# A change to a kernel

A Trainium2 kernel in raw Bass. Each change is traced through the code before it is run; then its result is given, and at the end why.

## The inputs

From the reference program:

~~~python
kernel_name = 'mk_conv_seq_d2_conv_nchw256_7ca1c2'
~~~

The reference program's inputs, by name, type and shape:

~~~text
x: float32 [4, 256, 64, 64]
L0_conv_w1: float32 [16, 256]
L0_conv_b1: float32 [16]
L1_conv_weights: float32 [256, 256, 3, 3]
L1_conv_gamma: float32 [256]
L1_conv_beta: float32 [256]
~~~

## The kernel

This version passes the check below.

~~~python
from contextlib import ExitStack
import numpy as np
import concourse.bass as bass
from concourse import mybir
F32 = mybir.dt.float32
F32R = mybir.dt.float32r
BF16 = mybir.dt.bfloat16
I16 = mybir.dt.int16
ALU = mybir.AluOpType
ACT = mybir.ActivationFunctionType
AX = mybir.AxisListType
ds = bass.ds
NB, C, H, W = 4, 256, 64, 64
N = H * W
CT = C // 128
KF = 16
SPLIT_A = (1, 1, 2, 2, 1, 3)
SPLIT_B = (1, 2, 1, 2, 3, 1)
KE = KF * len(SPLIT_A)
KS = KE + 3
MT = N // 128
QC = 256
QT = QC // 128
CH = N // QC
GM = 4
G = MT // GM
RP = 4
SC = 512
SCN = QT * N // SC
SL = N // 512
XQ = 4
DEN = 10.0
EPS = 1e-5
TAPS = 9
PW = W + 2
RC = 8
NRC = H // RC
def items_of(parts):
    out = []
    for g in range(G):
        if "spread" in parts and g < G - 1:
            out += [(g, "xt", 0), (g, "xt", 1)]
        if "border" in parts and g == G - 1:
            out += [(g, "xt", 0), (g, "xt", 1)]
        if g == 1 and "last" not in parts:
            out += [(g, "shift", 0)]
        if g == 1:
            out += [(g, "back", 0)]
        if "project" in parts and g in (2, 5):
            out += [(g, "project", 0)]
        if "scan" in parts:
            out += [(g, "scan", 0), (g, "scan", 1)]
    return {(g, kind, k): n % 2 for n, (g, kind, k) in enumerate(out)}
def walk(eng, chunk):
    with eng.Fori(0, NB - 1) as b:
        chunk(b, 0, ("scan", "spread"))
        with eng.Fori(1, 3) as j:
            chunk(b, j, ("scan",))
        with eng.Fori(3, 3 + SL // 2) as j:
            chunk(b, j, ("scan", "project"))
        with eng.Fori(3 + SL // 2, CH - 2) as j:
            chunk(b, j, ("scan",))
        chunk(b, CH - 2, ("scan", "scan_next"))
        chunk(b, CH - 1, ("scan", "scan_next", "border"))
    chunk(NB - 1, 0, ("scan", "spread"))
    with eng.Fori(1, CH - 2) as j:
        chunk(NB - 1, j, ("scan",))
    chunk(NB - 1, CH - 2, ())
    chunk(NB - 1, CH - 1, ("last",))
def attention(nc, x, w1r, cols, ident, x2d):
    with ExitStack() as ctx:
        def sb(name, shape, dt):
            return ctx.enter_context(nc.sbuf_tensor(name, shape, dt))
        def ps(name, shape, dt=F32):
            return ctx.enter_context(nc.psum_tensor(name, shape, dt))
        def sem(name):
            return ctx.enter_context(nc.semaphore(name))
        xn = sb("xn", [128, CT, N], F32)
        xh = sb("xh", [128, MT, C + 2], F32R)
        xl = sb("xl", [128, MT, C], F32R)
        A = sb("A", [128, N], BF16)
        Bq = sb("Bq", [128, N], BF16)
        An = sb("An", [128, N], BF16)
        Bn = sb("Bn", [128, N], BF16)
        P = sb("P", [128, 2, GM * QC], F32)
        Ph = sb("Ph", [128, RP, GM, QC], F32R)
        Pl = sb("Pl", [128, RP, GM, QC], F32R)
        w1s = sb("w1s", [128, CT, 128], F32)
        col = sb("col", [128, 8], F32)
        idf = sb("idf", [128, 128], F32)
        idb = sb("idb", [128, 128], BF16)
        Fp = sb("Fp", [128, 512], F32)
        f1 = sb("f1", [128, 512], BF16)
        f2 = sb("f2", [128, 512], BF16)
        ta = sb("ta", [128, 512], F32)
        tb = sb("tb", [128, 512], F32)
        pm = sb("pm", [128, SCN], F32)
        negm = sb("negm", [128, QT], F32)
        ms = sb("ms", [128, 3 * QT], BF16)
        mr = sb("mr", [128, 2, QT], F32)
        mrow = sb("mrow", [3 * QT, 128], BF16)
        rd = sb("rd", [128, QT], F32)
        xs = sb("xs", [128, QT, C], F32)
        x2t = sb("x2t", [128, QT, C], F32)
        x2s = sb("x2s", [128, CT, QC], F32)
        pe2 = [ps(f"pe2_{k}", [128, GM * QC]) for k in range(2)]
        acc = [ps(f"acc_{i}", [128, 512]) for i in range(QT)]
        misc = [ps(f"misc_{k}", [128, 512]) for k in range(2)]
        const_in = sem("const_in")
        idb_done = sem("idb_done")
        fill_done = sem("fill_done")
        x_in = [sem(f"x_in{k}") for k in range(XQ)]
        f_filled = sem("f_filled")
        f_copied = sem("f_copied")
        split_step = sem("split_step")
        ab_done = sem("ab_done")
        border_done = sem("border_done")
        scan_filled = sem("scan_filled")
        scan_reduced = sem("scan_reduced")
        neg_done = sem("neg_done")
        ms_step = sem("ms_step")
        ms_done = sem("ms_done")
        m_filled = sem("m_filled")
        m_copied = sem("m_copied")
        m_stored = sem("m_stored")
        xt_filled = sem("xt_filled")
        xh_done = sem("xh_done")
        xl_done = sem("xl_done")
        e_done = sem("e_done")
        ph_done = sem("ph_done")
        pl_done = sem("pl_done")
        av_done = sem("av_done")
        acc_done = sem("acc_done")
        rd_done = sem("rd_done")
        evac_done = sem("evac_done")
        xs_done = sem("xs_done")
        back_filled = sem("back_filled")
        back_copied = sem("back_copied")
        x2_stored = sem("x2_stored")
        block = ctx.enter_context(nc.Block())
        @block.sync
        def _(sp):
            sp.dma_start(w1s[:], w1r.rearrange("(t p) k -> p t k", p=128)).then_inc(const_in, 16)
            sp.dma_start(col[:], cols).then_inc(const_in, 16)
            sp.dma_start(idf[:], ident).then_inc(const_in, 16)
            def load_x(at):
                batch = x[ds(at, C * N)].rearrange("(t p n) -> p t n", p=128, n=N)
                for k in range(XQ):
                    sp.dma_start(xn[:, :, k * (N // XQ):(k + 1) * (N // XQ)],
                                 batch[:, :, k * (N // XQ):(k + 1) * (N // XQ)]).then_inc(x_in[k], 16)
            def store_shift(due, dst):
                sp.wait_ge(m_copied, due)
                sp.dma_start(dst, mrow[:, :]).then_inc(m_stored, 16)
            def store_x2(due, at):
                sp.wait_ge(back_copied, due)
                sp.dma_start(x2d[ds(at, C * QC)].rearrange("(p n) -> p n", p=128),
                             x2s[:, :, :].rearrange("p c n -> p (c n)")).then_inc(x2_stored, 16)
            load_x(0)
            store_shift(1, Bn[KE:KS, 0:QC].rearrange("k (i c) -> k i c", i=QT))
            def ahead(value):
                return value if isinstance(value, int) else sp.snap(value)
            def chunk(b, j, parts):
                t = b * CH + j
                shift_due, back_due, x2_at = ahead(t + 2), ahead(t + 1), ahead(t * (C * QC))
                if "border" in parts:
                    dst = Bn[KE:KS, 0:QC]
                else:
                    dst = Bq[KE:KS, ds(ahead((j + 1) * QC), QC)] if "last" not in parts else None
                if "spread" in parts and not isinstance(b, int):
                    spread_due, x_at = ahead((b + 1) * (MT // 2)), ahead((b + 1) * (C * N))
                if "last" not in parts:
                    store_shift(shift_due, dst.rearrange("k (i c) -> k i c", i=QT))
                store_x2(back_due, x2_at)
                if "spread" in parts and not isinstance(b, int):
                    sp.wait_ge(xt_filled, spread_due)
                    load_x(x_at)
            walk(sp, chunk)
            store_x2(NB * CH + 1, NB * CH * C * QC)
            sp.wait_ge(x2_stored, 16 * (NB * CH + 1) + 1)
        @block.tensor
        def _(pe):
            pe.wait_ge(const_in, 48)
            pe.wait_ge(idb_done, 1)
            held = {0: None, 1: None}
            def take(bank):
                if held[bank]:
                    pe.wait_ge(*held[bank])
            def project(s, sl, bank, b=None):
                if isinstance(sl, int):
                    pe.wait_ge(x_in[sl * XQ // SL], 16)
                take(bank)
                for c in range(CT):
                    mm = pe.matmul(misc[bank][:], w1s[:, c, :], xn[:, c, ds(sl * 512, 512)],
                                   start=c == 0, stop=c == CT - 1)
                mm.then_inc(f_filled, 1)
                held[bank] = (f_copied, s + 1)
            def scan(T, i, q0, bank, a, bq):
                take(bank)
                mc = i % (N // SC)
                pe.matmul(misc[bank][:], a[0:KE, ds(q0 + (i // (N // SC)) * 128, 128)],
                          bq[0:KE, mc * SC:(mc + 1) * SC], start=True, stop=True).then_inc(scan_filled, 1)
                held[bank] = (scan_reduced, T * SCN + i + 1)
            def shift(T, bank):
                pe.wait_ge(ms_done, T + 1)
                take(bank)
                pe.transpose(misc[bank][0:3 * QT, 0:64].bitcast(BF16), ms[:, :], idb[:, :]).then_inc(m_filled, 1)
                held[bank] = (m_copied, T + 1)
            def back(t, bank):
                pe.wait_ge(evac_done, t * 2 + 2)
                take(bank)
                for c in range(CT):
                    for i in range(QT):
                        mm = pe.transpose(misc[bank][:, c * QC + i * 128:c * QC + (i + 1) * 128],
                                          x2t[:, i, c * 128:(c + 1) * 128], idf[:, :])
                mm.then_inc(back_filled, 1)
                held[bank] = (back_copied, t + 1)
            def spread(b, k, bank):
                take(bank)
                for h in range(2):
                    for c in range(CT):
                        m = 2 * k + h
                        mm = pe.transpose(misc[bank][:, h * C + c * 128:h * C + (c + 1) * 128],
                                          xn[:, c, m * 128:(m + 1) * 128], idf[:, :])
                mm.then_inc(xt_filled, 1)
                held[bank] = (xl_done, b * (MT // 2) + k + 1)
            def energy(g, c0):
                for k in range(GM):
                    m = g * GM + k
                    mm = pe.matmul(pe2[g % 2][:, k * QC:(k + 1) * QC], A[0:KS, m * 128:(m + 1) * 128],
                                   Bq[0:KS, ds(c0, QC)], start=True, stop=True)
                mm.then_inc(e_done, 1)
            def attend(t, g):
                pe.wait_ge(pl_done, t * G + (g + 1))
                for i in range(QT):
                    if g == 0:
                        pe.wait_ge(evac_done, t * 2 + (i + 1))
                    for k in range(GM):
                        m = g * GM + k
                        first, last = g == 0 and k == 0, g == G - 1 and k == GM - 1
                        ph = Ph[:, g % RP, k, i * 128:(i + 1) * 128]
                        pl = Pl[:, g % RP, k, i * 128:(i + 1) * 128]
                        pe.matmul(acc[i][:, 0:C + 2], ph, xh[:, m, :], start=first, stop=False)
                        pe.matmul(acc[i][:, 0:C], ph, xl[:, m, :], start=False, stop=False)
                        mm = pe.matmul(acc[i][:, 0:C + 2], pl, xh[:, m, :], start=False, stop=last)
                        if last and i < QT - 1:
                            mm.then_inc(acc_done, 1)
                        if k == GM - 1 and i == QT - 1:
                            mm.then_inc(av_done, 1)
            for s in range(SL):
                project(s, s, (s + 1) % 2)
            pe.wait_ge(ab_done, 2 * SL)
            for i in range(SCN):
                scan(0, i, 0, (i + 1) % 2, An, Bn)
            shift(0, 1)
            pe.wait_ge(fill_done, 1)
            spread(0, 0, 0)
            spread(0, 1, 1)
            for i in range(SCN):
                scan(1, i, QC, i % 2, An, Bn)
            pe.wait_ge(border_done, 2)
            energy(0, 0)
            energy(1, 0)
            def chunk(b, j, parts):
                t = b * CH + j
                bank = items_of(parts)
                if "last" in parts:
                    held[0], held[1] = (m_copied, t + 1), (back_copied, t)
                else:
                    for k in range(2):
                        held[k] = (scan_reduced, (t + 1) * SCN + (SCN - 1 + k))
                for g in range(G):
                    if "last" not in parts or g < G - 2:
                        pe.wait_ge(ph_done, t * G + (g + 1))
                        if g < G - 2:
                            energy(g + 2, j * QC)
                        else:
                            if g == G - 2:
                                pe.wait_ge(m_stored, (t + 2) * 16)
                            if "border" in parts and g == G - 2:
                                pe.wait_ge(border_done, (b + 2) * 2)
                            energy(g + 2 - G, 0 if "border" in parts else (j + 1) * QC)
                    for (g_, kind, k), bk in bank.items():
                        if g_ != g:
                            continue
                        if kind == "xt":
                            if "border" in parts:
                                for q in range(XQ):
                                    pe.wait_ge(x_in[q], (b + 2) * 16)
                                spread(b + 1, k, bk)
                            else:
                                spread(b, 2 * (g + 1) + k, bk)
                        elif kind == "shift":
                            shift(t + 1, bk)
                        elif kind == "back":
                            back(t, bk)
                        elif kind == "project":
                            sl = (j - 3) * 2 + (0 if g == 2 else 1)
                            for q in range(XQ):
                                pe.wait_ge(x_in[q], (b + 2) * 16)
                            project((b + 1) * SL + sl, sl, bk)
                        elif "scan_next" in parts:
                            scan(t + 2, 2 * g + k, (j - (CH - 2)) * QC, bk, An, Bn)
                        else:
                            scan(t + 2, 2 * g + k, (j + 2) * QC, bk, A, Bq)
                    if "spread" in parts:
                        pe.wait_ge(xl_done, b * (MT // 2) + 2 * (g + 1))
                    attend(t, g)
            walk(pe, chunk)
            held[0], held[1] = (back_copied, NB * CH), None
            back(NB * CH, 0)
        @block.scalar
        def _(act):
            def exps(q, g):
                act.wait_ge(e_done, q + 1)
                if not (isinstance(q, int) and q < 2):
                    act.wait_ge(pl_done, q - 1)
                nc.scalar.activation(P[:, g % 2, :], pe2[g % 2][:], ACT.Exp)
                if not (isinstance(q, int) and q < 2):
                    act.wait_ge(av_done, q - 1)
                nc.scalar.activation(Ph[:, g % RP, :, :].rearrange("p k n -> p (k n)"), pe2[g % 2][:],
                                     ACT.Exp).then_inc(ph_done, 1)
            def project(s, bank):
                act.wait_ge(f_filled, s + 1)
                act.wait_ge(ab_done, s * 2)
                nc.scalar.activation(Fp[0:KS, :], misc[bank][0:KS, :], ACT.Identity,
                                     bias=col[0:KS, 0:1]).then_inc(f_copied, 1)
            def spread(b, k, bank, seen):
                act.wait_ge(xt_filled, b * (MT // 2) + k + 1)
                act.wait_ge(xs_done, seen + 1)
                nc.scalar.copy(xh[:, 2 * k:2 * k + 2, 0:C],
                               misc[bank][:].rearrange("p (m c) -> p m c", m=2)).then_inc(xh_done, 1)
            def back(t, bank):
                act.wait_ge(back_filled, t + 1)
                act.wait_ge(x2_stored, t * 16 + 1)
                nc.scalar.copy(x2s[:, :, :].rearrange("p c n -> p (c n)"), misc[bank][:]).then_inc(back_copied, 1)
            act.wait_ge(const_in, 48)
            for s in range(SL):
                project(s, (s + 1) % 2)
            for k in range(2):
                spread(0, k, k, 0)
            for g in range(2):
                exps(g, g)
            def chunk(b, j, parts):
                t = b * CH + j
                bank = items_of(parts)
                for g in range(G):
                    if "last" not in parts or g < G - 2:
                        exps(t * G + (g + 2), (g + 2) % G)
                    for (g_, kind, k), bk in bank.items():
                        if g_ != g:
                            continue
                        if kind == "xt":
                            if "border" in parts:
                                spread(b + 1, k, bk, b * CH + 2)
                            else:
                                spread(b, 2 * (g + 1) + k, bk, b * CH)
                        elif kind == "back":
                            back(t, bk)
                        elif kind == "project":
                            project((b + 1) * SL + ((j - 3) * 2 + (0 if g == 2 else 1)), bk)
            walk(act, chunk)
            back(NB * CH, 0)
        @block.vector
        def _(dve):
            dve.wait_ge(const_in, 48)
            nc.vector.memset(x2t[:], 0.0).then_inc(evac_done, 2)
            nc.vector.tensor_copy(idb[:], idf[:]).then_inc(idb_done, 1)
            def split(s, sl):
                dve.wait_ge(f_copied, s + 1)
                nc.vector.tensor_copy(f1[0:KS, :], Fp[0:KS, :]).then_inc(split_step, 1)
                dve.wait_ge(split_step, s * 4 + 1)
                nc.vector.scalar_tensor_tensor(f2[0:KS, :], f1[0:KS, :], -1.0, Fp[0:KS, :],
                                               ALU.mult, ALU.add).then_inc(split_step, 1)
                nc.vector.scalar_tensor_tensor(ta[0:KS, :], f1[0:KS, :], col[0:KS, 1:2], Fp[0:KS, :],
                                               ALU.mult, ALU.add).then_inc(split_step, 1)
                nc.vector.scalar_tensor_tensor(tb[0:KS, :], f1[0:KS, :], col[0:KS, 3:4], Fp[0:KS, :],
                                               ALU.mult, ALU.add).then_inc(split_step, 1)
                dve.wait_ge(split_step, s * 4 + 4)
                nc.vector.scalar_tensor_tensor(An[0:KS, ds(sl * 512, 512)], f2[0:KS, :], col[0:KS, 2:3],
                                               ta[0:KS, :], ALU.mult, ALU.add).then_inc(ab_done, 1)
                nc.vector.scalar_tensor_tensor(Bn[0:KS, ds(sl * 512, 512)], f2[0:KS, :], col[0:KS, 4:5],
                                               tb[0:KS, :], ALU.mult, ALU.add).then_inc(ab_done, 1)
            def scan(T, i, bank):
                dve.wait_ge(scan_filled, T * SCN + (i + 1))
                nc.vector.tensor_reduce(pm[:, i:i + 1], misc[bank][:], AX.X, ALU.max).then_inc(scan_reduced, 1)
                per = N // SC
                if i % per == per - 1:
                    h = i // per
                    dve.wait_ge(scan_reduced, T * SCN + (i + 1))
                    dve.wait_ge(ms_done, T)
                    nc.vector.tensor_reduce(negm[:, h:h + 1], pm[:, h * per:(h + 1) * per], AX.X, ALU.max,
                                            negate=True).then_inc(neg_done, 1)
            def shift(T, bank):
                dve.wait_ge(m_filled, T + 1)
                dve.wait_ge(m_stored, T * 16)
                nc.vector.tensor_copy(mrow[:, :], misc[bank][0:3 * QT, 0:64].bitcast(BF16)).then_inc(m_copied, 1)
            def border(b, t):
                dve.wait_ge(ab_done, (b + 1) * (2 * SL))
                dve.wait_ge(m_stored, (t + 1) * 16)
                nc.vector.tensor_copy(A[0:KS, :], An[0:KS, :]).then_inc(border_done, 1)
                nc.vector.tensor_copy(Bq[0:KS, :], Bn[0:KS, :]).then_inc(border_done, 1)
            def spread(b, k, bank):
                dve.wait_ge(xh_done, b * (MT // 2) + k + 1)
                nc.vector.tensor_tensor(xl[:, 2 * k:2 * k + 2, :], misc[bank][:].rearrange("p (m c) -> p m c", m=2),
                                        xh[:, 2 * k:2 * k + 2, 0:C].bitcast(F32), ALU.subtract).then_inc(xl_done, 1)
            def lower(q, g):
                dve.wait_ge(ph_done, q + 1)
                nc.vector.tensor_tensor(Pl[:, g % RP, :, :].rearrange("p k n -> p (k n)"), P[:, g % 2, :],
                                        Ph[:, g % RP, :, :].rearrange("p k n -> p (k n)").bitcast(F32),
                                        ALU.subtract).then_inc(pl_done, 1)
            def evacuate(t, i):
                if i < QT - 1:
                    dve.wait_ge(acc_done, t + 1)
                else:
                    dve.wait_ge(av_done, t * G + (G + 2))
                nc.vector.reciprocal(rd[:, i:i + 1], acc[i][:, C:C + 1]).then_inc(rd_done, 1)
                dve.wait_ge(rd_done, t * 2 + (i + 1))
                dve.wait_ge(xs_done, t + 2)
                dve.wait_ge(back_filled, t + 1)
                nc.vector.scalar_tensor_tensor(x2t[:, i, :], acc[i][:, 0:C], rd[:, i:i + 1], xs[:, i, :],
                                               ALU.mult, ALU.add).then_inc(evac_done, 1)
            for s in range(SL):
                split(s, s)
            for i in range(SCN):
                scan(0, i, (i + 1) % 2)
            shift(0, 1)
            for k in range(2):
                spread(0, k, k)
            border(0, 0)
            for i in range(SCN):
                scan(1, i, i % 2)
            lower(0, 0)
            def chunk(b, j, parts):
                t = b * CH + j
                bank = items_of(parts)
                for g in range(G):
                    for (g_, kind, k), bk in bank.items():
                        if g_ != g:
                            continue
                        if kind == "xt":
                            if "border" in parts:
                                spread(b + 1, k, bk)
                            else:
                                spread(b, 2 * (g + 1) + k, bk)
                        elif kind == "shift":
                            shift(t + 1, bk)
                        elif kind == "scan":
                            scan(t + 2, 2 * g + k, bk)
                    if "project" in parts and g in (3, 6):
                        sl = (j - 3) * 2 + (0 if g == 3 else 1)
                        split((b + 1) * SL + sl, sl)
                    if "last" not in parts or g < G - 1:
                        lower(t * G + (g + 1), (g + 1) % G)
                    if "border" in parts and g == G - 3:
                        dve.wait_ge(e_done, (t + 1) * G)
                        border(b + 1, t + 1)
                    if g == G - 1:
                        for i in range(QT):
                            evacuate(t, i)
            walk(dve, chunk)
        @block.gpsimd
        def _(pool):
            nc.gpsimd.memset(xh[:, :, C:C + 2].bitcast(F32), DEN).then_inc(fill_done, 1)
            pool.wait_ge(fill_done, 1)
            nc.gpsimd.memset(mr[:], 0.0).then_inc(av_done, 2)
            nc.gpsimd.memset(xs[:], 0.0).then_inc(xs_done, 1)
            nc.gpsimd.memset(x2s[:], 0.0).then_inc(x2_stored, 1)
            pool.wait_ge(av_done, 2)
            def parts_of_max(T):
                pool.wait_ge(neg_done, T * QT + QT)
                pool.wait_ge(m_filled, T)
                nc.gpsimd.tensor_tensor(ms[:, 0:QT], negm[:], mr[:, 1, :], ALU.add).then_inc(ms_step, 1)
                pool.wait_ge(ms_step, T * 3 + 1)
                nc.gpsimd.tensor_tensor(mr[:, 0, :], negm[:], ms[:, 0:QT], ALU.subtract).then_inc(ms_step, 1)
                pool.wait_ge(ms_step, T * 3 + 2)
                nc.gpsimd.tensor_tensor(ms[:, QT:2 * QT], mr[:, 0, :], mr[:, 1, :], ALU.add).then_inc(ms_step, 1)
                pool.wait_ge(ms_step, T * 3 + 3)
                nc.gpsimd.tensor_tensor(ms[:, 2 * QT:3 * QT], mr[:, 0, :], ms[:, QT:2 * QT],
                                        ALU.subtract).then_inc(ms_done, 1)
            parts_of_max(0)
            def chunk(b, j, parts):
                t = b * CH + j
                if "last" not in parts:
                    parts_of_max(t + 1)
                pool.wait_ge(evac_done, t * 2 + 2)
                if "spread" in parts:
                    pool.wait_ge(xl_done, b * (MT // 2) + 2)
                else:
                    pool.wait_ge(xl_done, (b + 1) * (MT // 2))
                nc.gpsimd.tensor_tensor(xs[:], xh[:, ds(j * QT, QT), 0:C].bitcast(F32),
                                        xl[:, ds(j * QT, QT), :].bitcast(F32), ALU.add).then_inc(xs_done, 1)
            walk(pool, chunk)
def convolution(nc, wn, wt, gb, x2d, out):
    SLOT = (0, 1, 2, 0)
    LAST = (1, 2, 3, 0)
    PIECE = N // 4
    HH = H // 2
    with ExitStack() as ctx:
        def sb(name, shape, dt):
            return ctx.enter_context(nc.sbuf_tensor(name, shape, dt))
        def sem(name):
            return ctx.enter_context(nc.semaphore(name))
        xr = [sb(f"xr{k}", [128, CT, N], F32) for k in range(3)]
        Y = sb("Y", [128, CT, NB, N], I16)
        pad = sb("pad", [128, 2, CT, HH + 2, PW], BF16)
        ws = sb("ws", [128, CT, TAPS, C], BF16)
        z = sb("z", [128, 2, PIECE], F32)
        g2 = sb("g2", [128, 4], F32)
        st = sb("st", [128, CT, NB * NRC, 6], F32)
        mv = sb("mv", [128, CT, 2], F32)
        al = sb("al", [128, CT], F32)
        sm = sb("sm", [128, 12, CT], F32)
        py = [ctx.enter_context(nc.psum_tensor(f"py{k}", [128, 512], F32)) for k in range(4)]
        w_in = sem("w_in")
        w_signed = sem("w_signed")
        w_summed = sem("w_summed")
        pad_zero = sem("pad_zero")
        r_in = [[sem(f"r_in{slot}_{k}") for k in range(4)] for slot in range(3)]
        signed = sem("signed")
        y_filled = sem("y_filled")
        y_copied = sem("y_copied")
        stats_done = sem("stats_done")
        step = sem("step")
        root_in = sem("root_in")
        root_done = sem("root_done")
        coef_done = sem("coef_done")
        z_done = sem("z_done")
        r_done = sem("r_done")
        stored = sem("stored")
        block = ctx.enter_context(nc.Block())
        SM = (lambda k: sm[:, k, :])
        @block.sync
        def _(sp):
            for c in range(CT):
                sp.dma_start(xr[2][:, c, 0:TAPS * C], wt[c]).then_inc(w_in, 16)
            for c in range(CT):
                sp.dma_start(xr[1][:, c, 0:TAPS * C], wn[c]).then_inc(w_in, 16)
            sp.dma_start(g2[:], gb).then_inc(w_in, 16)
            x2v = x2d.rearrange("(t p n) -> t p n", p=128, n=CT * QC)
            def load(b, slot):
                per = CH // 4
                for k in range(4):
                    for c in range(CT):
                        sp.dma_start(xr[slot][:, c, k * PIECE:(k + 1) * PIECE].rearrange("p (j n) -> p j n", n=QC),
                                     x2v[1 + b * CH + k * per:1 + b * CH + (k + 1) * per, :, c * QC:(c + 1) * QC]
                                     .rearrange("j p n -> p j n")).then_inc(r_in[slot][k], 16)
            load(0, 0)
            sp.wait_ge(w_summed, CT)
            load(1, 1)
            sp.wait_ge(w_signed, CT)
            load(2, 2)
            sp.wait_ge(signed, CT * 2)
            load(3, 0)
            n = 0
            for b in LAST:
                for c in range(CT):
                    for k in range(4):
                        n += 1
                        sp.wait_ge(r_done, n)
                        slot = SLOT[b] if b else 1
                        sp.dma_start(out[b, c * 128:(c + 1) * 128, k * PIECE:(k + 1) * PIECE],
                                     xr[slot][:, c, k * PIECE:(k + 1) * PIECE]).then_inc(stored, 16)
                if b == LAST[0]:
                    sp.wait_ge(stored, 16 * n)
                    load(0, 1)
            sp.wait_ge(stored, 16 * n)
        @block.gpsimd
        def _(pool):
            nc.gpsimd.memset(pad[:].rearrange("p a c h w -> p (a c h w)"), 0.0).then_inc(pad_zero, 1)
            nc.gpsimd.memset(z[:], 0.0).then_inc(y_copied, 4)
        @block.scalar
        def _(act):
            act.wait_ge(w_in, 16 * (2 * CT + 1))
            for c in range(CT):
                nc.scalar.activation(ws[:, c, :, :].rearrange("p t o -> p (t o)"), xr[2][:, c, 0:TAPS * C],
                                     ACT.Sign).then_inc(w_signed, 1)
            act.wait_ge(pad_zero, 1)
            def signs(b, half):
                if b >= 1:
                    act.wait_ge(y_filled, ((b - 1) * 2 + half + 1) * (NRC // 2) * CT)
                for k in ((0, 1, 2), (1, 2, 3))[half]:
                    act.wait_ge(r_in[SLOT[b]][k], 32 if b < 3 else 64)
                for c in range(CT):
                    to = pad[:, half, c, 1:HH + 2, 1:1 + W] if half == 0 else pad[:, half, c, 0:HH + 1, 1:1 + W]
                    r0 = 0 if half == 0 else HH - 1
                    nc.scalar.activation(to, xr[SLOT[b]][:, c, r0 * W:(r0 + HH + 1) * W]
                                         .rearrange("p (h w) -> p h w", w=W), ACT.Sign).then_inc(signed, 1)
            signs(0, 0)
            for b in range(NB):
                for half in range(2):
                    if 2 * b + half + 1 < 2 * NB:
                        signs(b + half, 1 - half)
                    with act.Fori(0, NRC // 4) as h:
                        for u in range(2):
                            for o in range(CT):
                                n = (b * NRC + half * (NRC // 2) + u) * CT + o
                                act.wait_ge(y_filled, h * (2 * CT) + (n + 1))
                                nc.scalar.copy(Y[:, o, b, ds(h * (2 * RC * W) + (half * HH + u * RC) * W, RC * W)],
                                               py[u * CT + o][:]).then_inc(y_copied, 1)
            act.wait_ge(root_in, 1)
            nc.scalar.activation(SM(3), SM(2), ACT.Sqrt).then_inc(root_done, 1)
            act.wait_ge(coef_done, 2)
            n = 0
            for b in LAST:
                for c in range(CT):
                    for k in range(4):
                        if n >= 2:
                            act.wait_ge(r_done, n - 1)
                        nc.scalar.activation(z[:, n % 2, :], Y[:, c, b, k * PIECE:(k + 1) * PIECE], ACT.Identity,
                                             scale=sm[:, 7, c:c + 1], bias=sm[:, 9, c:c + 1]).then_inc(z_done, 1)
                        n += 1
        @block.tensor
        def _(pe):
            pe.wait_ge(w_signed, CT)
            for b in range(NB):
                for half in range(2):
                    pe.wait_ge(signed, CT * (2 * b + half + 1))
                    with pe.Fori(0, NRC // 4) as h:
                        for u in range(2):
                            for o in range(CT):
                                n = (b * NRC + half * (NRC // 2) + u) * CT + o
                                pe.wait_ge(y_copied, h * (2 * CT) + (n + 1))
                                for c in range(CT):
                                    for tap in range(TAPS):
                                        dy, dx = divmod(tap, 3)
                                        mm = pe.matmul(py[u * CT + o][:], ws[:, c, tap, o * 128:(o + 1) * 128],
                                                       pad[:, half, c, ds(h * (2 * RC) + (u * RC + dy), RC), dx:dx + W],
                                                       start=c == 0 and tap == 0,
                                                       stop=c == CT - 1 and tap == TAPS - 1)
                                mm.then_inc(y_filled, 1)
        @block.vector
        def _(dve):
            dve.wait_ge(w_in, 16 * (2 * CT + 1))
            for c in range(CT):
                nc.vector.tensor_reduce(al[:, c:c + 1], xr[1][:, c, 0:TAPS * C], AX.X, ALU.add,
                                        apply_absolute_value=True).then_inc(w_summed, 1)
            for b in range(NB):
                with dve.Fori(0, NRC // 2) as h:
                    for u in range(2):
                        for o in range(CT):
                            dve.wait_ge(y_copied, h * (2 * CT) + (b * NRC * CT + u * CT + o + 5))
                            nc.vector.bn_stats(st[:, o, ds(h * 2 + (b * NRC + u), 1), :].rearrange("p a s -> p (a s)"),
                                               Y[:, o, b, ds(h * (2 * RC * W) + u * RC * W, RC * W)]
                                               ).then_inc(stats_done, 1)
            dve.wait_ge(stats_done, NB * NRC * CT)
            dve.wait_ge(w_summed, CT)
            count = [0]
            def then(ins):
                count[0] += 1
                ins.then_inc(step, 1)
                dve.wait_ge(step, count[0])
            for c in range(CT):
                then(nc.vector.bn_aggr(mv[:, c, :], st[:, c, :, :].rearrange("p a s -> p (a s)")))
            then(nc.vector.tensor_scalar(SM(0), al[:], 1.0 / (C * TAPS), None, ALU.mult))
            then(nc.vector.tensor_tensor(SM(1), SM(0), mv[:, :, 1], ALU.mult))
            then(nc.vector.tensor_tensor(SM(10), SM(1), SM(0), ALU.mult))
            nc.vector.tensor_scalar(SM(2), SM(10), EPS, None, ALU.add).then_inc(root_in, 1)
            dve.wait_ge(root_done, 1)
            then(nc.vector.reciprocal(SM(4), SM(3)))
            then(nc.vector.tensor_tensor(SM(5), SM(4), SM(0), ALU.mult))
            then(nc.vector.tensor_tensor(SM(7), SM(5), g2[:, 0:2], ALU.mult))
            then(nc.vector.tensor_tensor(SM(8), SM(7), mv[:, :, 0], ALU.mult))
            nc.vector.tensor_tensor(SM(9), g2[:, 2:4], SM(8), ALU.subtract).then_inc(coef_done, 2)
            n = 0
            for b in LAST:
                for c in range(CT):
                    for k in range(4):
                        n += 1
                        dve.wait_ge(z_done, n)
                        slot = SLOT[b] if b else 1
                        dve.wait_ge(r_in[slot][k], 64 if b in (3, 0) else 32)
                        r = xr[slot][:, c, k * PIECE:(k + 1) * PIECE]
                        nc.vector.tensor_tensor(r, z[:, (n - 1) % 2, :], r, ALU.add).then_inc(r_done, 1)
def build(nc, x, w1r, cols, ident, wn, wt, gb, x2d, out):
    attention(nc, x, w1r, cols, ident, x2d)
    convolution(nc, wn, wt, gb, x2d, out)
def kernel(x, L0_conv_w1, L0_conv_b1, L1_conv_weights, L1_conv_gamma, L1_conv_beta):
    import concourse.bacc as bacc
    from concourse.bass_utils import run_bass_kernel_spmd as run
    f32 = np.float32
    w1, b1, w = (np.asarray(a) for a in (L0_conv_w1, L0_conv_b1, L1_conv_weights))
    w1r = np.zeros((C, 128), f32)
    cols = np.zeros((128, 8), f32)
    for r, (a, q) in enumerate(zip(SPLIT_A, SPLIT_B)):
        rows = slice(r * KF, (r + 1) * KF)
        w1r[:, rows] = w1.T
        cols[rows, 0] = b1
        for k, part in ((1, a), (3, q)):
            cols[rows, k] = -1.0 if part >= 2 else 0.0
            cols[rows, k + 1] = -1.0 if part >= 3 else 0.0
    cols[KE:KS, 0] = 1.0
    gb = np.concatenate([np.asarray(a).reshape(CT, 128).T for a in (L1_conv_gamma, L1_conv_beta)], axis=1)
    arrays = {
        "x": np.ascontiguousarray(np.asarray(x).reshape(-1)),
        "w1r": w1r, "cols": cols, "ident": np.eye(128, dtype=f32),
        "wn": np.ascontiguousarray(w.reshape(CT, 128, C * TAPS)),
        "wt": np.ascontiguousarray(w.reshape(C, CT, 128, TAPS).transpose(1, 2, 3, 0).reshape(CT, 128, TAPS * C)),
        "gb": np.ascontiguousarray(gb),
    }
    nc = bacc.Bacc("TRN2", target_bir_lowering=False, num_devices=1)
    args = [nc.dram_tensor(n, a.shape, F32, kind="ExternalInput").ap() for n, a in arrays.items()]
    args.append(nc.dram_tensor("x2", ((NB * CH + 1) * C * QC,), F32, kind="Internal").ap())
    args.append(nc.dram_tensor("out", (NB, C, N), F32, kind="ExternalOutput").ap())
    build(nc, *args)
    return run(nc, [arrays], core_ids=[0]).results[0]["out"].reshape(NB, C, H, W)
~~~

## The check

Each version is built for the chip and then run in the instruction-level simulator with its race detector on. The run must end, and the outputs must be finite and agree with the reference within bounds. A version can fail by a data race, a semaphore race, a deadlock, NaN or inf, wrong values, a read of memory that it has not written, or a refusal by the build. The simulator fills memory that was never written with NaN and refuses most reads of bytes that still belong to an earlier tile.

## Change 1, to the kernel above

~~~diff
--- before.py
+++ after.py
@@ -38,27 +38,25 @@
 def items_of(parts):
     out = []
     for g in range(G):
-        if "spread" in parts and g < G - 1:
-            out += [(g, "xt", 0), (g, "xt", 1)]
-        if "border" in parts and g == G - 1:
-            out += [(g, "xt", 0), (g, "xt", 1)]
+        if "project" in parts and g in (2, 5):
+            out += [(g, "project", 0)]
+        if "scan" in parts:
+            out += [(g, "scan", 0), (g, "scan", 1)]
         if g == 1 and "last" not in parts:
             out += [(g, "shift", 0)]
         if g == 1:
             out += [(g, "back", 0)]
-        if "project" in parts and g in (2, 5):
-            out += [(g, "project", 0)]
-        if "scan" in parts:
-            out += [(g, "scan", 0), (g, "scan", 1)]
+        if "spread" in parts and g < G - 1 or "border" in parts and g == G - 1:
+            out += [(g, "xt", 0), (g, "xt", 1)]
     return {(g, kind, k): n % 2 for n, (g, kind, k) in enumerate(out)}
 def walk(eng, chunk):
     with eng.Fori(0, NB - 1) as b:
         chunk(b, 0, ("scan", "spread"))
         with eng.Fori(1, 3) as j:
             chunk(b, j, ("scan",))
-        with eng.Fori(3, 3 + SL // 2) as j:
+        with eng.Fori(3, 3 + SL) as j:
             chunk(b, j, ("scan", "project"))
-        with eng.Fori(3 + SL // 2, CH - 2) as j:
+        with eng.Fori(3 + SL, CH - 2) as j:
             chunk(b, j, ("scan",))
         chunk(b, CH - 2, ("scan", "scan_next"))
         chunk(b, CH - 1, ("scan", "scan_next", "border"))
@@ -185,19 +183,17 @@
             def take(bank):
                 if held[bank]:
                     pe.wait_ge(*held[bank])
-            def project(s, sl, bank, b=None):
-                if isinstance(sl, int):
-                    pe.wait_ge(x_in[sl * XQ // SL], 16)
+            def project(s, sl, half, bank):
                 take(bank)
                 for c in range(CT):
-                    mm = pe.matmul(misc[bank][:], w1s[:, c, :], xn[:, c, ds(sl * 512, 512)],
+                    mm = pe.matmul(misc[bank][:, 0:256], w1s[:, c, :], xn[:, c, ds(sl * 512 + half * 256, 256)],
                                    start=c == 0, stop=c == CT - 1)
                 mm.then_inc(f_filled, 1)
-                held[bank] = (f_copied, s + 1)
+                held[bank] = (f_copied, s * 2 + (half + 1))
             def scan(T, i, q0, bank, a, bq):
                 take(bank)
-                mc = i % (N // SC)
-                pe.matmul(misc[bank][:], a[0:KE, ds(q0 + (i // (N // SC)) * 128, 128)],
+                mc = i // QT
+                pe.matmul(misc[bank][:], a[0:KE, ds(q0 + (i % QT) * 128, 128)],
                           bq[0:KE, mc * SC:(mc + 1) * SC], start=True, stop=True).then_inc(scan_filled, 1)
                 held[bank] = (scan_reduced, T * SCN + i + 1)
             def shift(T, bank):
@@ -246,25 +242,33 @@
                             mm.then_inc(acc_done, 1)
                         if k == GM - 1 and i == QT - 1:
                             mm.then_inc(av_done, 1)
-            for s in range(SL):
-                project(s, s, (s + 1) % 2)
-            pe.wait_ge(ab_done, 2 * SL)
+            pe.wait_ge(fill_done, 1)
+            for s in range(SL + 1):
+                if s < SL:
+                    if s % (SL // XQ) == 0:
+                        pe.wait_ge(x_in[s // (SL // XQ)], 16)
+                    for half in range(2):
+                        project(s, s, half, half)
+                if s > 0:
+                    pe.wait_ge(ab_done, 2 * s + 1)
+                    for i in range(QT):
+                        scan(0, (s - 1) * QT + i, 0, i % 2, An, Bn)
+            shift(0, 0)
             for i in range(SCN):
-                scan(0, i, 0, (i + 1) % 2, An, Bn)
-            shift(0, 1)
-            pe.wait_ge(fill_done, 1)
+                scan(1, i, QC, (i + 1) % 2, An, Bn)
             spread(0, 0, 0)
-            spread(0, 1, 1)
-            for i in range(SCN):
-                scan(1, i, QC, i % 2, An, Bn)
             pe.wait_ge(border_done, 2)
             energy(0, 0)
+            spread(0, 1, 1)
             energy(1, 0)
             def chunk(b, j, parts):
                 t = b * CH + j
                 bank = items_of(parts)
                 if "last" in parts:
                     held[0], held[1] = (m_copied, t + 1), (back_copied, t)
+                elif "spread" in parts:
+                    for k in range(2):
+                        held[k] = (xl_done, b * (MT // 2) + (k + 1))
                 else:
                     for k in range(2):
                         held[k] = (scan_reduced, (t + 1) * SCN + (SCN - 1 + k))
@@ -294,10 +298,9 @@
                         elif kind == "back":
                             back(t, bk)
                         elif kind == "project":
-                            sl = (j - 3) * 2 + (0 if g == 2 else 1)
-                            for q in range(XQ):
+                            for q in range(XQ if g == 2 else 0):
                                 pe.wait_ge(x_in[q], (b + 2) * 16)
-                            project((b + 1) * SL + sl, sl, bk)
+                            project((b + 1) * SL + (j - 3), j - 3, g // 5, bk)
                         elif "scan_next" in parts:
                             scan(t + 2, 2 * g + k, (j - (CH - 2)) * QC, bk, An, Bn)
                         else:
@@ -319,10 +322,12 @@
                     act.wait_ge(av_done, q - 1)
                 nc.scalar.activation(Ph[:, g % RP, :, :].rearrange("p k n -> p (k n)"), pe2[g % 2][:],
                                      ACT.Exp).then_inc(ph_done, 1)
-            def project(s, bank):
-                act.wait_ge(f_filled, s + 1)
-                act.wait_ge(ab_done, s * 2)
-                nc.scalar.activation(Fp[0:KS, :], misc[bank][0:KS, :], ACT.Identity,
+            def project(s, half, bank):
+                n = slice(half * 256, (half + 1) * 256)
+                act.wait_ge(f_filled, s * 2 + (half + 1))
+                act.wait_ge(ab_done, s * 2 + 1)
+                nc.scalar.activation(Fp[0:KS, n], misc[bank][0:KS, 0:256], ACT.Identity, bias=col[0:KS, 0:1])
+                nc.scalar.activation(f1[0:KS, n], misc[bank][0:KS, 0:256], ACT.Identity,
                                      bias=col[0:KS, 0:1]).then_inc(f_copied, 1)
             def spread(b, k, bank, seen):
                 act.wait_ge(xt_filled, b * (MT // 2) + k + 1)
@@ -335,11 +340,11 @@
                 nc.scalar.copy(x2s[:, :, :].rearrange("p c n -> p (c n)"), misc[bank][:]).then_inc(back_copied, 1)
             act.wait_ge(const_in, 48)
             for s in range(SL):
-                project(s, (s + 1) % 2)
+                for half in range(2):
+                    project(s, half, half)
             for k in range(2):
                 spread(0, k, k, 0)
-            for g in range(2):
-                exps(g, g)
+                exps(k, k)
             def chunk(b, j, parts):
                 t = b * CH + j
                 bank = items_of(parts)
@@ -357,25 +362,24 @@
                         elif kind == "back":
                             back(t, bk)
                         elif kind == "project":
-                            project((b + 1) * SL + ((j - 3) * 2 + (0 if g == 2 else 1)), bk)
+                            project((b + 1) * SL + (j - 3), g // 5, bk)
             walk(act, chunk)
             back(NB * CH, 0)
         @block.vector
         def _(dve):
             dve.wait_ge(const_in, 48)
             nc.vector.memset(x2t[:], 0.0).then_inc(evac_done, 2)
+            nc.vector.memset(f2[:], 0.0).then_inc(ab_done, 1)
             nc.vector.tensor_copy(idb[:], idf[:]).then_inc(idb_done, 1)
             def split(s, sl):
-                dve.wait_ge(f_copied, s + 1)
-                nc.vector.tensor_copy(f1[0:KS, :], Fp[0:KS, :]).then_inc(split_step, 1)
-                dve.wait_ge(split_step, s * 4 + 1)
+                dve.wait_ge(f_copied, s * 2 + 2)
                 nc.vector.scalar_tensor_tensor(f2[0:KS, :], f1[0:KS, :], -1.0, Fp[0:KS, :],
                                                ALU.mult, ALU.add).then_inc(split_step, 1)
                 nc.vector.scalar_tensor_tensor(ta[0:KS, :], f1[0:KS, :], col[0:KS, 1:2], Fp[0:KS, :],
                                                ALU.mult, ALU.add).then_inc(split_step, 1)
                 nc.vector.scalar_tensor_tensor(tb[0:KS, :], f1[0:KS, :], col[0:KS, 3:4], Fp[0:KS, :],
                                                ALU.mult, ALU.add).then_inc(split_step, 1)
-                dve.wait_ge(split_step, s * 4 + 4)
+                dve.wait_ge(split_step, s * 3 + 3)
                 nc.vector.scalar_tensor_tensor(An[0:KS, ds(sl * 512, 512)], f2[0:KS, :], col[0:KS, 2:3],
                                                ta[0:KS, :], ALU.mult, ALU.add).then_inc(ab_done, 1)
                 nc.vector.scalar_tensor_tensor(Bn[0:KS, ds(sl * 512, 512)], f2[0:KS, :], col[0:KS, 4:5],
@@ -383,19 +387,17 @@
             def scan(T, i, bank):
                 dve.wait_ge(scan_filled, T * SCN + (i + 1))
                 nc.vector.tensor_reduce(pm[:, i:i + 1], misc[bank][:], AX.X, ALU.max).then_inc(scan_reduced, 1)
-                per = N // SC
-                if i % per == per - 1:
-                    h = i // per
-                    dve.wait_ge(scan_reduced, T * SCN + (i + 1))
+                if i == SCN - 1:
+                    dve.wait_ge(scan_reduced, T * SCN + SCN)
                     dve.wait_ge(ms_done, T)
-                    nc.vector.tensor_reduce(negm[:, h:h + 1], pm[:, h * per:(h + 1) * per], AX.X, ALU.max,
+                    nc.vector.tensor_reduce(negm[:], pm[:].rearrange("p (k i) -> p i k", i=QT), AX.X, ALU.max,
                                             negate=True).then_inc(neg_done, 1)
             def shift(T, bank):
                 dve.wait_ge(m_filled, T + 1)
                 dve.wait_ge(m_stored, T * 16)
                 nc.vector.tensor_copy(mrow[:, :], misc[bank][0:3 * QT, 0:64].bitcast(BF16)).then_inc(m_copied, 1)
             def border(b, t):
-                dve.wait_ge(ab_done, (b + 1) * (2 * SL))
+                dve.wait_ge(ab_done, (b + 1) * (2 * SL) + 1)
                 dve.wait_ge(m_stored, (t + 1) * 16)
                 nc.vector.tensor_copy(A[0:KS, :], An[0:KS, :]).then_inc(border_done, 1)
                 nc.vector.tensor_copy(Bq[0:KS, :], Bn[0:KS, :]).then_inc(border_done, 1)
@@ -421,14 +423,14 @@
                                                ALU.mult, ALU.add).then_inc(evac_done, 1)
             for s in range(SL):
                 split(s, s)
+                for i in range(QT):
+                    scan(0, s * QT + i, i % 2)
+            shift(0, 0)
             for i in range(SCN):
-                scan(0, i, (i + 1) % 2)
-            shift(0, 1)
+                scan(1, i, (i + 1) % 2)
+            border(0, 0)
             for k in range(2):
                 spread(0, k, k)
-            border(0, 0)
-            for i in range(SCN):
-                scan(1, i, i % 2)
             lower(0, 0)
             def chunk(b, j, parts):
                 t = b * CH + j
@@ -446,9 +448,8 @@
                             shift(t + 1, bk)
                         elif kind == "scan":
                             scan(t + 2, 2 * g + k, bk)
-                    if "project" in parts and g in (3, 6):
-                        sl = (j - 3) * 2 + (0 if g == 3 else 1)
-                        split((b + 1) * SL + sl, sl)
+                    if "project" in parts and g == G - 2:
+                        split((b + 1) * SL + (j - 3), j - 3)
                     if "last" not in parts or g < G - 1:
                         lower(t * G + (g + 1), (g + 1) % G)
                     if "border" in parts and g == G - 3:
@@ -467,7 +468,7 @@
             nc.gpsimd.memset(x2s[:], 0.0).then_inc(x2_stored, 1)
             pool.wait_ge(av_done, 2)
             def parts_of_max(T):
-                pool.wait_ge(neg_done, T * QT + QT)
+                pool.wait_ge(neg_done, T + 1)
                 pool.wait_ge(m_filled, T)
                 nc.gpsimd.tensor_tensor(ms[:, 0:QT], negm[:], mr[:, 1, :], ALU.add).then_inc(ms_step, 1)
                 pool.wait_ge(ms_step, T * 3 + 1)
~~~

### Trace

1. The diff in order.
- `items_of`: order within a group becomes project, scans, shift, back, xt.
- `walk`: project chunks are j = 3..10, plain ones 11..13.
- PE `project`: half slices in `misc[bank][:, 0:256]`, `f_copied` counts two per slice.
- PE `scan`: `mc = i // QT`, row block `i % QT`.
- PE prologue: projection interleaved with scan 0; shift, scan 1, spreads and energies reordered.
- PE `chunk`: new `held` for "spread"; project's `x_in` waits only at g = 2.
- ACT `project`: writes `Fp` and bf16 `f1`, waits on `ab_done` offset by 1; prologue interleaves spreads and exps.
- DVE: `f2` memset increments `ab_done`; three split steps; one `negm` reduction; border offset; prologue reorder; split at g = 6.
- Pool: `neg_done >= T + 1`.

2. `ab_done` counts. The memset gives 1, each split gives 2, so splits 0..s-1 leave 2s+1. ACT waits `s * 2 + 1` before writing `Fp`/`f1` of slice s: at s=0 this is 1, at s=7 it is 15, at s=8 (first slice of the next batch) 17. The last readers of `Fp` and `f1` are the three steps of split s-1, awaited by DVE itself before the two `ab_done` writes. The write-after-read closes there. `border(b)` waits `(b+1)*16+1`: 17 for b=0, matching eight splits plus the memset.

3. Does DVE see both ACT outputs? Only the `f1` activation carries `f_copied`; the `Fp` one has no increment. The Trainium skill ("TensorE: Matmul & The Clock Gate") makes the ScalarE queue strict FIFO, and `exps` has the same shape: `P` is written without an increment before `ph_done`. This FIFO is the dependency; the two instructions write different buffers and neither reads the other's output, so only in-order completion is needed. `split` waits `s * 2 + 2`, both halves. `f1` is an SBUF bf16 output, `misc` a PSUM fp32 input, both legal on ScalarE. Each output half is 256 columns, as is the PSUM source.

4. `split_step`: three increments per split, wait `s * 3 + 3`. `f2`, `ta`, `tb` are all complete. The removed wait guarded the DVE-written `f1`, which ACT now writes. Rows KE:KS give Fp = f1 = 1, f2 = 0, so An and Bn hold 1 there as before.

5. Prologue on PE. s=0: banks 0,1 are projected, `f_copied` targets 1,2. s=1: project takes 1 and 2, sets 3 and 4; then `ab_done >= 3`, scan(0,0) on bank 0 takes 3 and scan(0,1) on bank 1 takes 4. ACT reaches 3 and 4 once `ab_done` is 3, which split 0 gives without any scan. DVE then reduces both scans, and split 1 proceeds. s=2 project takes `scan_reduced` 1 and 2. No cycle. s=8: `ab_done >= 17`, scans 14 and 15. Scan i reads Bn slice `i // 2` = s-1 and An columns 0:256, both from slices already split. Split s meanwhile writes columns 512s onward, disjoint bytes. `x_in[s//2]` is waited at even s; a quarter is 1024 columns, two slices.

6. Shift and scan 1. `shift(0, 0)` needs `ms_done >= 1`, from `neg_done >= 1` after scan(0,15). Bank 0 was held by `scan_reduced` 15. scan(1,0) uses bank 1 (16), scan(1,1) bank 0 (`m_copied` 1); DVE performs shift before these. Final holds are bank 1 at 31, bank 0 at 32. DVE border needs `m_stored >= 16`, reached by SP's first `store_shift`. PE spread(0,0) may precede border; energy waits `border_done`. ACT does spread 0, exps 0, spread 1, exps 1, and PE issues spread 0, energy 0, spread 1, energy 1: same order. DVE does border, then both spreads, then `lower(0, 0)`. No cycle; banks 0 and 1 agree on all three.

7. `negm` and `pm`. `pm` column i = 2k + block; `rearrange("p (k i) -> p i k", i=QT)` is [128,2,8], reduced on X to [128,2]. Loop scans use i = 2g+k, so block k and slice g: every slice 0..7 is covered for both blocks. DVE waits `scan_reduced` T*16+16 and `ms_done >= T`, so Pool has finished reading the old `negm`. One increment per T fits `T + 1`.

8. Bank parity and `held`. Plain chunk: g0 scans 0,1; g1 scans, shift, back; an even count, so i=14 ends on bank 0, i=15 on bank 1. Project chunk: project at g=2 is n=6 (bank 0), scans on banks 1,0 until g=4 (n=12); project at g=5 is n=13 (bank 1); scans are on banks 0,1 again. The reset `(t+1)*16+15+k` fits. Border chunk: xt at n=18,19, banks 0,1; the next chunk is "spread", held `xl_done` b*16+1 and +2: fits, and also the prologue with b=0. Spread chunk: every group is even and g=7 ends in scans, so chunk 1 fits. The last chunk's holds match the `()` chunk, shift on bank 0, back on bank 1.

9. Can project chunks deadlock? At g=2 PE issues energy 4, project, scan 4 on bank 1 (`back_copied` t+1), scan 5 on bank 0 (`f_copied` 2s+1). ACT's project follows exps 4, needing lower 2 (DVE g=1) and `av_done` tG+3, which with the initial 2 is attend 0. Both precede. At g=5, exps 7 needs lower 5 (DVE g=4) and attend 3; scan 11 takes 2s+2. DVE splits at g=6 after both halves, then lowers 7. Closed by these counts.

10. Spread chunk, group g: PE scans take `xl_done` of group g-1, xt takes `scan_reduced` (at g=1 `m_copied` and `back_copied`). DVE reduces scans before its xt subtraction and ACT copies between; `attend` needs 2(g+1) spreads, supplied by group g-1. At g=1 shift and back precede xt on PE, ACT's back precedes its xt, and DVE's shift precedes its xt. Border g=7: ACT's exps tG+9 needs lower 7 (DVE g=6) and attend 5; xt copies follow. All precede.

11. Reuse of `An`/`Bn`: chunk 3's first split follows the border copy on DVE and the reduced scan-next results, so no PE read is pending. Chunk 14's first An scan is guarded by `scan_reduced`, issued by DVE after split 7 in chunk 10. Skipping `x_in` at g=5 is covered by the g=2 waits on all four quarters; the load itself follows `xt_filled` (b+1)*16, which is 2+14 spreads.

12. Pool's `fill_done` increment waits on nothing, so PE's earlier wait is safe, and it still precedes every attend.

13. No fault was found. The riskiest new access is DVE reading ACT-written `Fp` and `f1`; `dve.wait_ge(f_copied, s * 2 + 2)` closes it forward and `act.wait_ge(ab_done, s * 2 + 1)` backward. The remaining risk is an overlooked ordering in the reshuffled bank schedule. The forecast is a pass.

Verdict before the run: it passes the check (chance of passing: 88 in 100).

### Result

The version passed the check.

## Why change 1 passed

A near version failed with a data race:

~~~text
PsumBankConflict: PSUM bank conflict (core 0): PE WRITE(misc_0) and the earlier Activation READ(misc_0) both use PSUM bank 6, partitions 0-31, and nothing orders them: the earlier instruction is Activation instruction #36 and engine PE is only synchronized with Activation instructions through #35.
Prior Instruction I-4116 : ACT TensorCopy wait:S[xs_done]>=1 out=[dt.float32r@xh_set+516:[[8256, 128], [258, 2], [1, 256]]] in=[dt.float32@misc_0_set:[[512, 128], [1, 512]]]  update:S[xh_done]++1
[cut]
~~~

From that version to this one:

~~~diff
--- before.py
+++ after.py
@@ -257,8 +257,8 @@
             for i in range(SCN):
                 scan(1, i, QC, (i + 1) % 2, An, Bn)
-            spread(0, 0, 1)
+            spread(0, 0, 0)
             pe.wait_ge(border_done, 2)
             energy(0, 0)
-            spread(0, 1, 0)
+            spread(0, 1, 1)
             energy(1, 0)
             def chunk(b, j, parts):
@@ -344,5 +344,5 @@
                     project(s, half, half)
             for k in range(2):
-                spread(0, k, 1 - k, 0)
+                spread(0, k, k, 0)
                 exps(k, k)
             def chunk(b, j, parts):
@@ -431,5 +431,5 @@
             border(0, 0)
             for k in range(2):
-                spread(0, k, 1 - k)
+                spread(0, k, k)
             lower(0, 0)
             def chunk(b, j, parts):
~~~

The bank schedule could most easily have broken at the join between the prologue and chunk 0. A spread chunk now overwrites PE's own record with `held[k] = (xl_done, b * (MT // 2) + (k + 1))`. For b = 0, that says bank 0 is free at `xl_done` 1 and bank 1 at 2. This is true only if spread(0, 0) used bank 0 and spread(0, 1) used bank 1, as `spread(0, 0, 0)` and `spread(0, 1, 1)` do. It also matches the border chunk, whose xt items are numbers 18 and 19.

The near version had `spread(0, 1, 0)`, so bank 0's last reader raised `xl_done` to 2, while the first scan of chunk 0 waited only for 1. The message fits: misc_0 is bank 6, after four banks of `pe2` and two of `acc`. The prior instruction writes xh at offset 516 = 2 × 258, which is k = 1, and increments `xh_done`. The PE write is not printed; it is likely scan(2, 0).

The rule comes from the message and agrees with the Trainium skill's PSUM page: two engines on one bank and quadrant must be ordered. The code supplies the wrong or right semaphore value.

On a chip. No chip run of this version is shown, and a pass in the simulator leaves that open.

The trace in hindsight. The forecast was right. Step 8 decided it: "held `xl_done` b*16+1 and +2: fits, and also the prologue with b=0" is exactly what the near version broke. Step 6 supplied the bank agreement of PE, ACT and DVE. Step 13 ranked the `Fp` and `f1` handoff as riskiest; the near run shows the reset of `held` as the place that broke. Step 3 rests on the skill's strict FIFO for the `Fp` write that carries no increment; the pass settles that doubt for the checker only. It also settles, for the checker, the deadlock doubts of steps 5, 6, 9 and 10.

To carry over. When generated code resets a bank's recorded wait at a block boundary, check for every path into the block, the prologue included, that the last user of each bank is the one whose semaphore value the reset names.
